# A change to a kernel

A Trainium2 kernel in raw Bass. Each change is traced through the code before it is run; then its result is given, and at the end why.

## The inputs

From the reference program:

~~~python
kernel_name = 'mk_gnn_resnorm_d4_gnn_r32_227a7b'
~~~

The reference program's inputs, by name, type and shape:

~~~text
x: float32 [3125, 64]
src: int32 [103125]
dst: int32 [103125]
edge_attr_64: float32 [103125, 64]
edge_type_4: int32 [103125]
edge_weight: float32 [103125]
L0_gnn_W_Q: float32 [2, 4, 8, 64, 8]
L0_gnn_W_K: float32 [2, 4, 8, 64, 8]
L0_gnn_W_V: float32 [2, 4, 8, 64, 8]
L0_gnn_W_concat: float32 [2, 4, 64, 64]
L0_gnn_sem_w: float32 [2, 64]
L0_gnn_sem_b: float32 [2]
L0_gnn_W_self: float32 [2, 64, 64]
L0_gnn_ln_g: float32 [2, 64]
L0_gnn_ln_b: float32 [2, 64]
L1_gnn_weight: float32 [64, 64]
L1_gnn_bias: float32 [64]
L2_gnn_M_W: float32 [64, 128]
L2_gnn_M_b: float32 [64]
L2_gnn_U_W: float32 [64, 128]
L2_gnn_U_b: float32 [64]
L3_gnn_W1: float32 [64, 64]
L3_gnn_a_src1: float32 [64]
L3_gnn_a_dst1: float32 [64]
L3_gnn_b1: float32 [64]
L3_gnn_W2: float32 [64, 64]
L3_gnn_a_src2: float32 [64]
L3_gnn_a_dst2: float32 [64]
L3_gnn_b2: float32 [64]
~~~

## The kernel

This version passes the check below. Parts that the changes do not touch are left out, as marked.

~~~python
from contextlib import ExitStack
import concourse.bass as bass
from concourse import mybir
P = 128
N = 3125
NB = -(-N // P)
NPAD = NB * P
LAST = N - (NB - 1) * P
E = 103125
C = 64
R = 4
H = 8
D = C // H
EC = 808
HALF = 4
DEPTH = 4
TURN = DEPTH * HALF
ETURN = 2 * HALF
PAIR = 2
PAIRS = (E - NB) // (PAIR * P) + NB
NC = -(-PAIRS * PAIR // TURN) * TURN
TURNS = NC // TURN
CP = NC + TURN
NPK = CP // HALF
ROWS = P * CP
META = 8
ROWW = C + META
(M_REL, M_SRC, M_DLO, M_TYPE, M_WEIGHT, M_SROW, M_SLO, M_SPARE) = range(META)
NOWHERE = 1 << 20
NOBODY = 200.0
SROWW = C + 1
TW = 2 * C
GW = C + 2
UC = C * 0 + 73
BANK = 512
BIG = 1.0e30
assert P * EC >= E and EC % ETURN == 0 and NPAD >= N
F32 = mybir.dt.float32
BF16 = mybir.dt.bfloat16
I32 = mybir.dt.int32
# ... lines 41 to 43 left out
IN_RANGE = "worked out on the chip from 25 blocks, so it is below that"
def psum_column(b):
    return b // 7 * BANK + b % 7 * UC
class Stage:
# ... lines 48 to 52 left out
    def __exit__(self, *a):
        said = self.ctx.__exit__(*a)
        if self.sems and a[0] is None:
            self.nc.clear_and_free_semaphores(self.sems)
            self.nc.all_engine_barrier()
        return said
    def sb(self, name, shape, dt=F32):
        return self.ctx.enter_context(self.nc.sbuf_tensor(f"{self.name}_{name}", shape, dt))
    def ps(self, name, shape, dt=F32):
        return self.ctx.enter_context(self.nc.psum_tensor(f"{self.name}_ps_{name}", shape, dt))
    def sem(self, name):
        self.sems.append(self.nc.alloc_semaphore(f"{self.name}_sem_{name}"))
        return self.sems[-1]
    def block(self):
        return self.ctx.enter_context(self.nc.Block())
def chain(engine, sem):
    count = [0]
    def link(instruction):
        count[0] += 1
        instruction.then_inc(sem, 1)
        engine.wait_ge(sem, count[0])
    return link
def wide(ap, n):
    return ap.unsqueeze(len(ap.shape)).to_broadcast([*ap.shape, n])
def load_constants(nc, g, src):
    with Stage(nc, "load") as s:
        loaded = s.sem("loaded")
        block = s.block()
        @block.sync
        def _(sp):
            n = 0
            for to, of in src:
                sp.dma_start(to, of).then_inc(loaded, 16)
                n += 16
            sp.wait_ge(loaded, n)
        @block.vector
        def _(dve):
            nc.vector.memset(g.ones[:, :], 1.0)
            nc.vector.memset(g.zeros[:, :], 0.0)
            nc.vector.memset(g.fill[:, :, :], 0.0)
def fill_tables(nc, g):
    with Stage(nc, "fill") as s:
        block = s.block()
        @block.vector
        def _(dve):
            nc.vector.memset(g.fill[:, :, C + M_DLO:C + M_DLO + 1], NOBODY)
            nc.vector.memset(g.fill[:, :, C + M_SLO:C + M_SLO + 1], NOBODY)
            nc.vector.memset(g.fill[:, :, C + M_SROW:C + M_SROW + 1].bitcast(I32), NOWHERE)
            nc.vector.memset(g.sfill[:, :, 0:C], 0.0)
            nc.vector.memset(g.sfill[:, :, C:C + 1], NOBODY)
# ... lines 103 to 143 stand in the diff
            sp.dma_start(g.slots.rearrange("(p n u) w -> p n (u w)", p=P, n=n),
                         g.fill[:, :, :].rearrange("p u w -> p (u w)").unsqueeze(1)
                         .to_broadcast([P, n, TURN * ROWW])).then_inc(filled, 16)
            sp.dma_start(g.sslots.rearrange("(p n u) w -> p n (u w)", p=P, n=n),
# ... lines 148 to 241 stand in the diff
    with Stage(nc, "scatter") as s:
        chan = [s.sb(f"chan{h}", [C, HALF * P]) for h in range(2)]
        row = [s.sb(f"row{h}", [P, HALF, ROWW]) for h in range(2)]
        to = [s.sb(f"to{h}", [P, HALF], I32) for h in range(2)]
        ps = [s.ps(f"msg{h}", [P, HALF, C]) for h in range(2)]
        chan_ready = [s.sem(f"chan_ready{h}") for h in range(2)]
        msg_ready = s.sem("msg_ready")
        row_ready = s.sem("row_ready")
        scattered = [s.sem(f"scattered{h}") for h in range(2)]
        row_free = s.sem("row_free")
        opened = s.sem("opened")
        block = s.block()
        @block.sync
        def _(sp):
            sp.sem_inc(row_free, 2)
            with sp.Fori(0, EC // ETURN) as i:
                for h in range(2):
                    sp.wait_ge(msg_ready, 2 * i + h + 1)
                    sp.dma_start(chan[h][:, :], g.attr[:, bass.ds(i * (ETURN * P) + h * HALF * P, HALF * P)]
                                 ).then_inc(chan_ready[h], 16)
        @block.scalar
        def _(act):
            with act.Fori(0, EC // ETURN) as i:
                for h in range(2):
                    act.wait_ge(scattered[h], 16 * HALF * i + 16 * HALF)
                    act.sem_inc(row_free, 1)
        @block.tensor
        def _(pe):
            pe.sem_inc(msg_ready, 2)
            with pe.Fori(0, EC // ETURN) as i:
                for h in range(2):
                    pe.wait_ge(chan_ready[h], 16 * i + 16)
                    pe.wait_ge(row_ready, 2 * i + h + 1)
                    for c in range(HALF):
                        last = nc.tensor.matmul(ps[h][:, c, :], chan[h][:, c * P:(c + 1) * P], g.w_msg_edge[:, :],
                                                start=True, stop=True)
                    last.then_inc(msg_ready, 1)
        @block.vector
        def _(dve):
            dve.sem_inc(row_ready, 2)
            with dve.Fori(0, EC // ETURN) as i:
                for h in range(2):
                    k = 2 * i + h
                    at = i * ETURN + h * HALF
                    dve.wait_ge(msg_ready, k + 3)
                    dve.wait_ge(row_free, k + 1)
                    nc.vector.tensor_tensor(row[h][:, :, 0:C], ps[h][:, :, :],
                                            g.b_msg[:, :].unsqueeze(1).to_broadcast([P, HALF, C]), ALU.add)
                    nc.vector.tensor_copy(row[h][:, :, C:ROWW], g.meta0[:, bass.ds(at, HALF), :])
                    nc.vector.tensor_copy(to[h][:, :], g.row0[:, bass.ds(at, HALF)]).then_inc(row_ready, 1)
        @block.gpsimd
        def _(pool):
            with pool.Fori(0, EC // ETURN) as i:
                for h in range(2):
                    pool.wait_ge(row_ready, 2 * i + h + 3)
                    pool.sem_inc(opened, 1)
                    for c in range(HALF):
                        pool.indirect_dma_start(g.slots, bass.IndirectOffsetOnAxis(ap=to[h][:, c:c + 1], axis=0),
                                                row[h][:, c, :], None, bounds_check=ROWS - 1, oob_is_err=False
                                                ).then_inc(scattered[h], 16)
            for h in range(2):
                pool.wait_ge(scattered[h], 16 * HALF * (EC // ETURN))
def load_meta(nc, g):
    with Stage(nc, "meta") as s:
        loaded = s.sem("loaded")
        block = s.block()
        @block.sync
        def _(sp):
            rows = g.slots.rearrange("(p n) w -> p n w", p=P)
            sp.dma_start(g.meta[:, :, :], rows[:, :, C:ROWW]).then_inc(loaded, 16)
            sp.wait_ge(loaded, 16)
    with Stage(nc, "mask") as s:
        block = s.block()
        @block.vector
        def _(dve):
            for r in range(R):
                nc.vector.tensor_scalar(g.mask[:, :, r], g.meta[:, :, M_TYPE], float(r), None, ALU.is_equal)
def node_product(nc, g, name, src, width, weight, outs):
    GROUP = 5
    units = [(b, o) for b in range(GROUP) for o in outs]
    U = len(units)
    with Stage(nc, name) as s:
        rows = s.sb("rows", [P, GROUP, width])
        cols = s.sb("cols", [width, GROUP, P])
        ps_t = s.ps("t", [width, GROUP, P])
        ps = [s.ps(f"p{j}", [P, BANK]) for j in range(4)]
# ... lines 328 to 333 left out
        block = s.block()
        @block.vector
        def _(dve):
            with dve.Fori(0, NB // GROUP) as i:
                dve.wait_ge(turned, i + 1)
                nc.vector.tensor_copy(rows[:, :, :], src[:, bass.ds(i * GROUP, GROUP), :]).then_inc(rows_ready, 1)
        @block.tensor
        def _(pe):
            pe.sem_inc(turned, 1)
            with pe.Fori(0, NB // GROUP) as i:
                pe.wait_ge(rows_ready, i + 1)
                pe.wait_ge(cols_ready, i + 1)
                pe.sem_inc(opened, 1)
                for b in range(GROUP):
                    last = nc.tensor.transpose(ps_t[:, b, :], rows[:, b, :], g.ident[:, :])
                last.then_inc(turned, 1)
                pe.wait_ge(cols_ready, i + 2)
                for u, (b, (c0, c1, to)) in enumerate(units):
                    before = u - 4 if u >= 4 else max(v for v in range(U) if v % 4 == u % 4) - U if U > u else 0
                    pe.wait_ge(taken, i * U + before + 1 + U)
                    nc.tensor.matmul(ps[u % 4][:, 0:c1 - c0], cols[:, b, :], weight[:, c0:c1],
                                     start=True, stop=True).then_inc(product, 1)
        @block.scalar
        def _(act):
            act.sem_inc(cols_ready, 1)
            act.sem_inc(taken, U)
            with act.Fori(0, NB // GROUP) as i:
                act.wait_ge(turned, i + 2)
                nc.scalar.copy(cols[:, :, :], ps_t[:, :, :]).then_inc(cols_ready, 1)
                for u, (b, (c0, c1, to)) in enumerate(units):
                    act.wait_ge(product, i * U + u + 1)
                    nc.scalar.copy(to[:, bass.ds(i * GROUP + b, 1), :], ps[u % 4][:, 0:c1 - c0].unsqueeze(1)
# ... lines 366 to 371 left out
def two_blocks(nc, engine, packed, k, shift, top):
    word = engine.value_load(packed[0:1, bass.ds(k, 1)])
    return [nc.s_assert_within((word >> (shift * j)) & ((1 << shift) - 1), 0, top,
                               skip_runtime_bounds_check_because=IN_RANGE) for j in range(2)]
def relation_products(nc, g, l):
    with Stage(nc, f"rel{l}") as s:
# ... lines 378 to 383 left out
        block = s.block()
        @block.sync
        def _(sp):
            rows = g.rel_table.rearrange("(r b p) w -> r p b w", r=R, p=P)
            for r in range(R):
                sp.dma_start(rows[r], kv[:, :, r * TW:(r + 1) * TW]).then_inc(written, 16)
            sp.wait_ge(written, 16 * R)
        @block.vector
        def _(dve):
            link = chain(dve, step)
            link(nc.vector.tensor_scalar(q[:, :, :], q[:, :, :], float(D) ** -0.5, None, ALU.mult))
            split_bf16(nc, link, [g.q_split[:, j, :, :] for j in range(3)], q[:, :, :], q[:, :, :])
def relation_pass(nc, g, l):
    W = R * C + R * H
    BY_DVE = 1
    AHEAD = DEPTH - 1
    with Stage(nc, f"relpass{l}") as s:
        idx = [s.sb(f"idx{h}", [P, HALF], I32) for h in range(DEPTH)]
# ... lines 402 to 409 left out
        ps_t = [s.ps(f"t{h}", [P, HALF, 2 * P], BF16) for h in range(2)]
        ps_q = [s.ps(f"q{h}", [P, HALF, R * C]) for h in range(2)]
        ps_s = [s.ps(f"s{j}", [P, BANK]) for j in range(2)]
# ... lines 413 to 428 left out
        block = s.block()
        @block.gpsimd
        def _(pool):
            with pool.Fori(0, TURNS) as i:
                for h in range(DEPTH):
# ... lines 434 to 436 left out
                    pool.sem_inc(opened, 1)
                    for c in range(HALF):
                        pool.indirect_dma_start(row[h][:, c, :], None, g.rel_table,
                                                bass.IndirectOffsetOnAxis(ap=idx[h][:, c:c + 1], axis=0)
                                                ).then_inc(gathered[h], 16)
        @block.scalar
        def _(act):
# ... lines 444 to 446 left out
            act.sem_inc(hot_t_ready, 2)
            act.sem_inc(hot_ready, 2)
            act.sem_inc(value_ready, DEPTH)
            take(0, 0)
            take(1, 1)
            with act.Fori(0, TURNS) as i:
                for h in range(DEPTH):
# ... lines 454 to 458 left out
                    for c in range(HALF):
                        for r in range(0 if c < HALF - BY_DVE else 1, R):
                            last = nc.scalar.mul(val[p][:, c, r * C:(r + 1) * C], row[h][:, c, C:TW],
                                                 g.mask[:, bass.ds(i * TURN + h * HALF + c, 1), r])
                    last.then_inc(value_ready, 1)
# ... lines 464 to 466 left out
        def _(pe):
            def turn(h, k):
                pe.wait_ge(hot_b_ready, k + 3)
                pe.wait_ge(hot_t_ready, k + 1)
                for c in range(HALF):
                    last = nc.tensor.transpose(ps_t[h % 2][:, c, 0:P], hot_b[h][:, c, :], g.ident_b[:, :])
                last.then_inc(turned, 1)
            def query(p, k, b):
                pe.wait_ge(hot_t_ready, k + 3)
                pe.wait_ge(query_used, k + 1)
                for c in range(HALF):
                    for j in range(3):
                        last = nc.tensor.matmul(ps_q[p][:, c, :], hot_t[p][:, c, :],
                                                g.q_split[:, j, bass.ds(b[c // PAIR], 1), :].squeeze(1),
                                                start=(j == 0), stop=(j == 2))
                last.then_inc(query_ready, 1)
            pe.sem_inc(turned, 2)
            pe.sem_inc(query_ready, 2)
            pe.sem_inc(summed, 1)
            for j in range(2):
                last = nc.tensor.matmul(ps_s[j][:, :], g.zeros[:, 0:P], g.zeros[:, :], start=True, stop=True)
            last.then_inc(summed, 1)
            turn(0, 0)
            turn(1, 1)
            query(0, 0, two_blocks(nc, pe, g.blk_dst, 1, 5, NB - 1))
            with pe.Fori(0, TURNS) as i:
                for h in range(DEPTH):
# ... lines 494 to 501 left out
                    for c in range(HALF):
                        last = nc.tensor.matmul(ps_s[c // PAIR][:, 0:W], hot[p][:, c, :], val[p][:, c, :],
                                                start=(c % PAIR == 0), stop=(c % PAIR == PAIR - 1))
                    last.then_inc(summed, 1)
        @block.vector
        def _(dve):
            def hots(h, at, chunks):
                for c in chunks:
                    last = nc.vector.tensor_scalar(hot_b[h][:, c, :], g.iota_b[:, :],
                                                   g.meta[:, bass.ds(at + c, 1), M_DLO], None, ALU.is_equal)
                return last
            def stage(h, at):
                gather_idx(nc, g, idx, h, at, M_REL).then_inc(idx_ready, 1)
            def add(j, b):
                to = g.acc[:, bass.ds(b, 1), :].squeeze(1)
                return nc.vector.tensor_tensor(to, ps_s[j][:, 0:W], to, ALU.add)
            dve.sem_inc(hot_b_ready, 2)
            dve.sem_inc(query_used, 2)
# ... lines 520 to 524 left out
            with dve.Fori(0, TURNS) as i:
                for h in range(DEPTH):
# ... lines 527 to 548 left out
                    nc.vector.tensor_tensor(en_m[:, :, :].rearrange("p c (r h) -> p (c r) h", r=R),
                                            en[:, :, :].rearrange("p c (r h) -> p (c r) h", r=R),
                                            wide(g.mask[:, bass.ds(at, HALF), :].rearrange("p c r -> p (c r)"), H),
                                            ALU.mult).then_inc(masked, 1)
                    hots(ahead, at_ahead, [HALF - 2])
                    dve.wait_ge(masked, k + 1)
                    nc.vector.scalar_tensor_tensor(val[p][:, :, R * C:W], en_m[:, :, :], 0.01, en_m[:, :, :],
                                                   ALU.mult, ALU.max).then_inc(energy_ready, 1)
# ... lines 557 to 569 left out
def layer_norm(nc, g, name, y, affine=None):
    with Stage(nc, name) as s:
# ... lines 572 to 576 left out
        block = s.block()
        @block.scalar
        def _(act):
            act.wait_ge(var_ready, 1)
            nc.scalar.activation(mean[:, :], mean[:, :], ACT.Sqrt).then_inc(sd_ready, 1)
        @block.vector
        def _(dve):
# ... lines 584 to 589 left out
            nc.vector.tensor_scalar(mean[:, :], mean[:, :], 1.0 / C, 1e-5, ALU.mult, ALU.add).then_inc(var_ready, 1)
# ... lines 591 to 597 left out
def relation_nodes(nc, g, l):
    RH = R * H
    with Stage(nc, f"relnode{l}") as s:
# ... lines 601 to 603 left out
        diag = s.sb("diag", [RH, RH])
# ... lines 605 to 609 left out
        with Stage(nc, f"alpha{l}") as a:
# ... lines 611 to 624 left out
            def _(pe):
                pe.wait_ge(part_ready, 1)
                nc.tensor.transpose(ps_a[0:RH, 0:P], part[:, :], g.ident[:, :]).then_inc(turned, 1)
                pe.wait_ge(diag_ready, 1)
                nc.tensor.matmul(ps_b[:, 0:RH], g.ones[0:RH, :], diag[:, :], start=True, stop=True).then_inc(shift_ready, 1)
                pe.wait_ge(sums_ready, 1)
                nc.tensor.matmul(ps_c[:, 0:RH], g.ones[:, :], part[:, :], start=True, stop=True).then_inc(total, 1)
            @block.scalar
            def _(act):
                act.wait_ge(shifted, 1)
                nc.scalar.activation(en[:, :, :], en[:, :, :], ACT.Exp).then_inc(exps, 1)
# ... lines 636 to 670 left out
            def _(act):
                act.wait_ge(shifted, 1)
                nc.scalar.activation(score[:, :, :], score[:, :, :], ACT.Exp).then_inc(exps, 1)
                act.wait_ge(sum_ready, 1)
                nc.scalar.activation(g.own[:, :, :], g.own[:, :, :], ACT.Gelu).then_inc(gelu, 1)
# ... lines 676 to 699 left out
        block = s.block()
        @block.vector
        def _(dve):
            nc.vector.tensor_tensor(g.x[:, :, :], g.x[:, :, :], g.h[:, :, :], ALU.add)
    layer_norm(nc, g, name + "_ln", g.x)
    with Stage(nc, name + "_next") as s:
        block = s.block()
        @block.vector
        def _(dve):
            nc.vector.tensor_copy(g.h[:, :, :], g.x[:, :, :])
# ... lines 710 to 714 left out
def weigh_pass(nc, g):
    with Stage(nc, "weigh") as s:
        split = s.sb("split", [P, 3, NB, C], BF16)
        to = [s.sb(f"to{h}", [P, HALF], I32) for h in range(DEPTH)]
# ... lines 719 to 732 left out
        block = s.block()
        @block.sync
        def _(sp):
            sp.sem_inc(row_free, DEPTH)
            with sp.Fori(0, TURNS) as i:
                for h in range(DEPTH):
                    sp.wait_ge(scattered[h], 16 * HALF * i + 16 * HALF)
                    sp.sem_inc(row_free, 1)
        @block.gpsimd
        def _(pool):
            with pool.Fori(0, TURNS) as i:
                for h in range(DEPTH):
                    pool.wait_ge(row_ready, DEPTH * i + h + 3)
                    pool.sem_inc(opened, 1)
# ... lines 747 to 753 left out
        def _(act):
            act.sem_inc(hot_t_ready, 2)
            with act.Fori(0, TURNS) as i:
                for h in range(DEPTH):
                    k, p = DEPTH * i + h, h % 2
                    act.wait_ge(turned, k + 3)
                    act.wait_ge(found, k + 1)
                    nc.scalar.copy(hot_t[p][:, :, :], ps_t[p][:, :, 0:P]).then_inc(hot_t_ready, 1)
        @block.tensor
        def _(pe):
            def turn(p, k):
                pe.wait_ge(hot_b_ready, k + 1)
                pe.wait_ge(hot_t_ready, k + 1)
                for c in range(HALF):
                    last = nc.tensor.transpose(ps_t[p][:, c, 0:P], hot_b[p][:, c, :], g.ident_b[:, :])
                last.then_inc(turned, 1)
            pe.sem_inc(turned, 2)
            pe.sem_inc(found, 2)
            turn(0, 0)
            with pe.Fori(0, TURNS) as i:
                for h in range(DEPTH):
# ... lines 775 to 779 left out
                    for c in range(HALF):
                        for j in range(3):
                            last = nc.tensor.matmul(ps_x[p][:, c, 0:C], hot_t[p][:, c, :],
                                                    split[:, j, bass.ds(b[c // PAIR], 1), :].squeeze(1),
                                                    start=(j == 0), stop=(j == 2))
                    last.then_inc(found, 1)
        @block.vector
        def _(dve):
            def hots(p, at, k):
                dve.wait_ge(turned, k + 1)
                one_hot(nc, g, hot_b[p][:, :, :], at, M_DLO).then_inc(hot_b_ready, 1)
            dve.sem_inc(row_ready, 2)
            hots(0, 0, 0)
            with dve.Fori(0, TURNS) as i:
                for h in range(DEPTH):
# ... lines 795 to 802 left out
                    gather_idx(nc, g, to, h, at, M_SROW).then_inc(row_ready, 1)
# ... lines 804 to 807 left out
        block = s.block()
        @block.vector
        def _(dve):
            link = chain(dve, step)
            link(nc.vector.tensor_copy(rest[:], of[:]))
            split_bf16(nc, link, [split[:, j] for j in range(3)], rest[:], rest[:])
def open_sums(nc, pe, g, ps_sum):
    for j in range(4):
        last = nc.tensor.matmul(ps_sum[:, j * BANK:(j + 1) * BANK], g.zeros[:, 0:P], g.zeros[:, :],
                                start=True, stop=True, skip_group_check=True)
    return last
def add_sums(nc, pe, ps_sum, col, hot, val, width):
    for c in range(HALF):
        last = nc.tensor.matmul(ps_sum[:, bass.ds(col[c // PAIR], width)], hot[:, c, :], val[:, c, :],
# ... lines 822 to 825 left out
        block = s.block()
        @block.vector
        def _(dve):
            for j in range(-(-NB // 7)):
                n = min(7, NB - 7 * j)
                nc.vector.tensor_copy(out[:, 7 * j:7 * j + n, 0:width],
                                      ps_sum[:, j * BANK:j * BANK + n * UC].rearrange("p (b w) -> p b w", w=UC)
                                      [:, :, 0:width])
def stream_sum_pass(nc, g, name, slots, width, columns, node, weight, out):
    with Stage(nc, name) as s:
        LOAD = 2 * HALF
        RING = 4
# ... lines 838 to 840 left out
        rows_ready = [s.sem(f"rows_ready{h}") for h in range(RING)]
        hot_ready = s.sem("hot_ready")
        summed = s.sem("summed")
        src = slots.rearrange("(p n) w -> p n w", p=P)
# ... lines 845 to 847 left out
        with Stage(nc, name + "_block") as t:
            block = t.block()
            @block.sync
            def _(sp):
                with sp.Fori(0, loops) as i:
                    for h in range(RING):
                        sp.wait_ge(summed, 2 * RING * i + 2 * h + 2)
                        sp.dma_start(rows[h][:, :, :], src[:, bass.ds((RING * i + h) * LOAD, LOAD), :]
                                     ).then_inc(rows_ready[h], 16)
            @block.vector
            def _(dve):
                with dve.Fori(0, loops) as i:
                    for n, (h, q) in enumerate(steps):
# ... lines 861 to 863 left out
                        dve.wait_ge(summed, k + 2 * RING - 3)
                        for c in range(HALF):
                            where = node(rows[h], q * HALF + c, at + c)
                            if weight is None:
                                last = nc.vector.tensor_scalar(hot[n % 4][:, c, :], g.iota[:, :], where, None,
                                                               ALU.is_equal)
                            else:
                                last = nc.vector.tensor_scalar(hot[n % 4][:, c, :], g.iota[:, :], where,
                                                               weight(at + c), ALU.is_equal, ALU.mult)
                        last.then_inc(hot_ready, 1)
            @block.tensor
            def _(pe):
                packed = g.col_src if weight is None else g.col_dst
                pe.sem_inc(summed, 2 * RING - 1)
# ... lines 878 to 887 left out
def message_pass(nc, g, out):
    with Stage(nc, "message") as s:
# ... lines 890 to 892 left out
        both = [s.sb(f"both{h}", [P, HALF, C]) for h in range(2)]
# ... lines 894 to 904 left out
        with Stage(nc, "message_block") as t:
            block = t.block()
            @block.sync
            def _(sp):
                src = g.slots.rearrange("(p n) w -> p n w", p=P)
                with sp.Fori(0, TURNS) as i:
                    for h in range(DEPTH):
                        sp.wait_ge(both_ready, DEPTH * i + h + 1)
                        sp.dma_start(own[h][:, :, :], src[:, bass.ds(i * TURN + h * HALF, HALF), 0:C]
                                     ).then_inc(own_ready[h], 16)
            @block.gpsimd
            def _(pool):
                with pool.Fori(0, TURNS) as i:
                    for h in range(DEPTH):
                        pool.wait_ge(idx_ready, DEPTH * i + h + 1)
                        pool.sem_inc(opened, 1)
# ... lines 921 to 925 left out
            def _(dve):
                dve.sem_inc(both_ready, DEPTH)
                for h in range(DEPTH):
                    gather_idx(nc, g, idx, h, h * HALF, M_SRC).then_inc(idx_ready, 1)
                with dve.Fori(0, TURNS) as i:
                    for h in range(DEPTH):
# ... lines 932 to 934 left out
                        one_hot(nc, g, hot[h % 2][:, :, :], at, M_DLO).then_inc(hot_ready, 1)
# ... lines 936 to 940 left out
                        gather_idx(nc, g, idx, h, at + TURN, M_SRC).then_inc(idx_ready, 1)
            @block.scalar
            def _(act):
                act.sem_inc(val_ready, 2)
                with act.Fori(0, TURNS) as i:
                    for h in range(DEPTH):
                        k = DEPTH * i + h
                        act.wait_ge(both_ready, k + 1 + DEPTH)
                        act.wait_ge(summed, k + 1)
                        nc.scalar.activation(val[h % 2][:, :, :], both[h % 2][:, :, :], ACT.Relu).then_inc(val_ready, 1)
            @block.tensor
            def _(pe):
                pe.sem_inc(summed, 1)
# ... lines 954 to 962 left out
def gat_max_pass(nc, g, l):
    with Stage(nc, f"gatmax{l}") as s:
# ... lines 965 to 967 left out
        far = [s.sb(f"far{h}", [P, HALF, P]) for h in range(2)]
# ... lines 969 to 972 left out
        ps = [s.ps(f"t{h}", [P, HALF, P]) for h in range(2)]
# ... lines 974 to 987 left out
        block = s.block()
        to = g.gat_rows.rearrange("(p n) w -> p n w", p=P)
        @block.sync
        def _(sp):
            with sp.Fori(0, TURNS) as i:
                for h in range(DEPTH):
                    sp.wait_ge(gathered[h], 16 * HALF * i + 16 * HALF)
                    sp.dma_start(to[:, bass.ds(i * TURN + h * HALF, HALF), :], row[h][:, :, :]).then_inc(stored[h], 16)
            for h in range(DEPTH):
                sp.wait_ge(stored[h], 16 * TURNS)
        @block.scalar
        def _(act):
            def measure(h, p, k):
                act.wait_ge(idx_ready, k + 1)
                act.wait_ge(score_ready, k + 1)
                for c in range(HALF):
                    last = nc.scalar.activation(far[p][:, c, :], g.iota[:, :], ACT.Abs, bias=dlo[h][:, c:c + 1],
                                                scale=-1.0)
# ... lines 1006 to 1026 left out
        def _(pe):
            def turn(p):
                for c in range(HALF):
                    last = nc.tensor.transpose(ps[p][:, c, :], score[p][:, c, :], g.ident[:, :])
# ... lines 1031 to 1040 left out
        def _(dve):
# ... lines 1042 to 1046 left out
            def lift(j, b):
                to = g.top[:, bass.ds(b, 1)]
# ... lines 1049 to 1056 left out
            with dve.Fori(0, TURNS) as i:
                before = two_blocks(nc, dve, g.blk_dst, DEPTH * i, 5, NB - 1)
                b = two_blocks(nc, dve, g.blk_dst, DEPTH * i + 1, 5, NB - 1)
                for h in range(DEPTH):
# ... lines 1061 to 1067 left out
                    for c in range(HALF):
                        last = nc.vector.tensor_scalar(score[p][:, c, :], g.iota[:, :], dlo[h][:, c:c + 1],
# ... lines 1070 to 1085 left out
                    before, b = b, after
# ... lines 1087 to 1093 left out
def look_up(nc, g, b, dlo, nodes, to, junk):
    for c in range(HALF):
        last = nc.vector.scalar_tensor_tensor(junk[:, c, :], g.iota[:, :], dlo[:, c:c + 1],
# ... lines 1097 to 1099 left out
def spread_nodes(nc, g, name, of, to):
    with Stage(nc, name) as s:
        by_block = s.sb("by_block", [NB, P])
        ps = s.ps("turn", [NB, P])
# ... lines 1104 to 1106 left out
        block = s.block()
        @block.tensor
        def _(pe):
            nc.tensor.transpose(ps[:, :], of, g.ident[:, :]).then_inc(turned, 1)
        @block.vector
        def _(dve):
            dve.wait_ge(turned, 1)
            nc.vector.tensor_copy(by_block[:, :], ps[:, :]).then_inc(taken, 1)
        @block.sync
        def _(sp):
            sp.wait_ge(taken, 1)
            sp.dma_start(g.node_row, by_block[:, :]).then_inc(moved, 16)
            sp.wait_ge(moved, 16)
            sp.dma_start(to[:, :, :], g.node_row.unsqueeze(0).to_broadcast([P, NB, P])).then_inc(moved, 16)
            sp.wait_ge(moved, 32)
def gat_sum_pass(nc, g, l, out):
    with Stage(nc, f"gatleaky{l}") as s:
        step = s.sem("step")
        block = s.block()
        @block.vector
        def _(dve):
            nc.vector.scalar_tensor_tensor(g.edge_leaky[:, 0:NC], g.edge_score[:, 0:NC], 0.2, g.edge_score[:, 0:NC],
                                           ALU.mult, ALU.max)
            nc.vector.memset(g.edge_leaky[:, NC:CP], 0.0)
    with Stage(nc, f"gatsum{l}") as s:
        RING = 8
# ... lines 1133 to 1135 left out
        ONES = 2
# ... lines 1137 to 1139 left out
        far = [s.sb(f"far{h}", [P, ONES, P]) for h in range(2)]
# ... lines 1141 to 1156 left out
        src = g.gat_rows.rearrange("(p n) w -> p n w", p=P)
        with Stage(nc, f"gatsum{l}_block") as t:
            block = t.block()
            @block.sync
            def _(sp):
                with sp.Fori(0, loops) as i:
                    for h in range(LOADS):
                        sp.wait_ge(summed, RING * i + 2 * h + 2)
                        sp.dma_start(rows[h][:, :, :], src[:, bass.ds((LOADS * i + h) * LOAD, LOAD), :]
                                     ).then_inc(rows_ready[h], 16)
# ... lines 1167 to 1210 left out
            def _(act):
# ... lines 1212 to 1216 left out
                with act.Fori(0, loops) as i:
                    for n in range(RING):
# ... lines 1219 to 1221 left out
                        for c in range(ONES):
                            last = nc.scalar.activation(far[n % 2][:, c, :], g.iota[:, :], ACT.Abs,
# ... lines 1224 to 1259 left out
        block = s.block()
        @block.scalar
        def _(act):
            act.wait_ge(square, 1)
            nc.scalar.activation(norm[:, :], norm[:, :], ACT.Sqrt).then_inc(root, 1)
# ... lines 1265 to 1278 left out
        block = s.block()
        @block.sync
        def _(sp):
            sp.dma_start(table.rearrange("(b p) w -> p b w", p=P), rows[:, :, :]).then_inc(stored, 16)
            sp.wait_ge(stored, 16)
# ... lines 1284 to 1292 left out
            def _(dve):
                nc.vector.tensor_copy(pair[:, :, 0:C], g.h[:, :, :])
        node_product(nc, g, "msgu", pair, 2 * C, g.w_upd, [(0, C, g.h)])
        step = s.sem("step")
        block = s.block()
        @block.vector
        def _(dve):
            link = chain(dve, step)
            link(nc.vector.tensor_tensor(g.h[:, :, :], g.h[:, :, :], g.b_upd.unsqueeze(1).to_broadcast([P, NB, C]),
                                         ALU.add))
            link(nc.vector.tensor_scalar(g.h[:, :, :], g.h[:, :, :], 0.0, None, ALU.max))
# ... lines 1304 to 1307 left out
        both = s.sb("both", [P, 2, NB])
# ... lines 1309 to 1334 left out
            def _(dve):
                link = chain(dve, step)
                def leaky(to, a, b):
                    link(nc.vector.tensor_tensor(tmp[:, :, 0], a, b, ALU.add))
                    link(nc.vector.scalar_tensor_tensor(to, tmp[:, :, 0], 0.2, tmp[:, :, 0], ALU.mult, ALU.max))
                leaky(both[:, 1, :], g.top[:, :], both[:, 0, :])
                leaky(self_e[:, :], table[:, :, C + 1], both[:, 0, :])
# ... lines 1342 to 1346 left out
            def _(dve):
                nc.vector.tensor_tensor(self_e[:, :], self_e[:, :], both[:, 1, :], ALU.subtract).then_inc(exp_in, 1)
            @block.scalar
            def _(act):
                act.wait_ge(exp_in, 1)
                nc.scalar.activation(self_e[:, :], self_e[:, :], ACT.Exp)
        gat_sum_pass(nc, g, l, agg)
        step = s.sem("step")
        block = s.block()
# ... lines 1356 to 1372 left out
def build(nc, d, out, stop=None):
    g = Held()
    ctx = ExitStack()
    with ctx:
        def sb(name, shape, dt=F32):
            return ctx.enter_context(nc.sbuf_tensor(name, shape, dt))
# ... lines 1379 to 1382 left out
        g.blk_dst = sb("blk_dst", [1, 1 + NPK], I32)
        g.col_dst = sb("col_dst", [1, 1 + NPK], I32)
        g.blk_src = sb("blk_src", [1, 1 + NPK], I32)
        g.col_src = sb("col_src", [1, 1 + NPK], I32)
        g.ident = sb("ident", [P, P])
        g.iota = sb("iota", [P, P])
        g.before = sb("before", [P, P])
# ... lines 1390 to 1392 left out
        g.zeros = sb("zeros", [P, BANK])
        g.ones = sb("ones", [P, P])
        g.pair_slot = sb("pair_slot", [NB, CP // PAIR])
# ... lines 1396 to 1451 left out
        with ExitStack() as relations:
# ... lines 1453 to 1456 left out
            for l in range(2):
                with nc.sbuf_tensor(f"acc{l}", [P, NB, R * C + R * H], F32) as acc:
# ... lines 1459 to 1484 left out
        block = s.block()
        @block.sync
        def _(sp):
            full = (NB - 1) * P
            sp.dma_start(out[0:full, :].rearrange("(b p) c -> p b c", p=P), what[:, 0:NB - 1, :]).then_inc(stored, 16)
            sp.dma_start(out[full:N, :], what[0:LAST, NB - 1, :]).then_inc(stored, 16)
            sp.wait_ge(stored, 32)
# ... lines 1492 to 1547 left out
~~~

## The check

Each version is built for the chip and then run in the instruction-level simulator with its race detector on. The run must end, and the outputs must be finite and agree with the reference within bounds. A version can fail by a data race, a semaphore race, a deadlock, NaN or inf, wrong values, a read of memory that it has not written, or a refusal by the build. The simulator fills memory that was never written with NaN and refuses most reads of bytes that still belong to an earlier tile.

## Change 1, to the kernel above

~~~diff
--- before.py
+++ after.py
@@ -103,41 +103,55 @@
             nc.vector.tensor_copy(g.ident_b[:, :], g.ident[:, :])
             nc.vector.tensor_copy(g.iota_b[:, :], g.iota[:, :])
 def route(nc, g):
+    RING = 5
+    PLACE = (0, 1, 0, 1, 2)
+    KEYS = range(2)
     with Stage(nc, "route") as s:
+        two = lambda name, shape, dt=F32: [s.sb(f"{name}{k}", shape, dt) for k in KEYS]
         hi_i = s.sb("hi_i", [P, EC], I32)
-        hi = s.sb("hi", [P, EC])
         lo_i = s.sb("lo_i", [P, EC], I32)
-        eq = s.sb("eq", [P, EC])
-        cum = s.sb("cum", [P, EC])
-        hit = s.sb("hit", [P, EC])
-        rank = s.sb("rank", [P, EC])
+        hi = two("hi", [P, EC])
         ones = s.sb("ones", [P, EC])
-        cnt = s.sb("cnt", [P, 32])
-        base = s.sb("base", [P, 32])
-        padded = s.sb("padded", [NB, 1])
-        padded_i = s.sb("padded_i", [NB, 1], I32)
-        start = s.sb("start", [NB, 1])
-        diag = s.sb("diag", [NB, NB])
-        begun = s.sb("begun", [NB, CP // PAIR])
+        far = [s.sb(f"far{r}", [P, EC]) for r in range(3)]
+        eq = [s.sb(f"eq{r}", [P, EC]) for r in range(RING)]
+        cum = [s.sb(f"cum{r}", [P, EC]) for r in range(RING)]
+        hit = [s.sb(f"hit{r}", [P, EC]) for r in range(RING)]
+        cnt = two("cnt", [P, 32])
+        base = two("base", [P, 32])
+        padded_i = two("padded_i", [NB, 1], I32)
+        padded = two("padded", [NB, 1])
+        start = two("start", [NB, 1])
+        diag = two("diag", [NB, NB])
+        begun = two("begun", [NB, CP // PAIR])
         blk = s.sb("blk", [1, CP // PAIR])
         bank_no = s.sb("bank_no", [1, CP // PAIR])
         col = s.sb("col", [1, CP // PAIR])
-        ps_tot = s.ps("tot", [NB, 1])
-        ps_start = s.ps("start", [NB, 1])
+        ps_tot = s.ps("tot", [NB, 2])
         ps_base = s.ps("base", [P, NB])
+        ps_start = s.ps("start", [NB, 2])
         ps_blk = s.ps("blk", [1, CP // PAIR])
+        ps_rank = [s.ps(f"rank{k}", [P, 2 * BANK]) for k in KEYS]
         filled = s.sem("filled")
         step = s.sem("step")
-        loop = [s.sem(f"loop{j}") for j in range(4)]
+        keyed = s.sem("keyed")
+        tallied = s.sem("tallied")
         counted = s.sem("counted")
         totals = s.sem("totals")
         rounded = s.sem("rounded")
         started = s.sem("started")
         diagonal = s.sem("diagonal")
         based = s.sem("based")
+        based_taken = s.sem("based_taken")
         begun_ready = s.sem("begun_ready")
         blocks = s.sem("blocks")
-        block = s.block()
+        blocks_taken = s.sem("blocks_taken")
+        measured = s.sem("measured")
+        eq_ready = s.sem("eq_ready")
+        scanned = s.sem("scanned")
+        hit_ready = s.sem("hit_ready")
+        ranked = s.sem("ranked")
+        block = s.block()
+        pieces = [(0, BANK), (BANK, EC)]
         @block.sync
         def _(sp):
             n = CP // TURN
@@ -148,94 +162,146 @@
                          g.sfill[:, :, :].rearrange("p u w -> p (u w)").unsqueeze(1)
                          .to_broadcast([P, n, TURN * SROWW])).then_inc(filled, 16)
             sp.wait_ge(filled, 32)
+        @block.scalar
+        def _(act):
+            act.sem_inc(measured, 2)
+            act.sem_inc(eq_ready, 2)
+            for k in KEYS:
+                act.wait_ge(keyed, k + 1)
+                with act.Fori(0, NB // RING) as i:
+                    for r in range(RING):
+                        b, j = i * RING + r, i * RING + (k * NB + r)
+                        act.wait_ge(eq_ready, j + 1)
+                        nc.scalar.activation(far[PLACE[r]][:, :], hi[k][:, :], ACT.Abs, bias=g.iota[:, bass.ds(b, 1)],
+                                             scale=-1.0).then_inc(measured, 1)
+                        act.wait_ge(measured, j + 3)
+                        act.wait_ge(hit_ready, j + 1)
+                        nc.scalar.activation(eq[r][:, :], far[PLACE[r]][:, :], ACT.Relu, bias=g.ones[:, 0:1],
+                                             scale=-1.0).then_inc(eq_ready, 1)
         @block.tensor
         def _(pe):
-            for k in range(2):
+            pe.sem_inc(ranked, RING)
+            for k in KEYS:
+                for c0, c1 in pieces:
+                    nc.tensor.matmul(ps_rank[k][:, c0:c1], g.zeros[:, 0:P], g.zeros[:, 0:c1 - c0],
+                                     start=True, stop=True, skip_group_check=True)
+            for k in KEYS:
                 pe.wait_ge(counted, k + 1)
-                nc.tensor.matmul(ps_tot[:, :], cnt[:, 0:NB], g.ones[:, 0:1],
+                nc.tensor.matmul(ps_tot[:, k:k + 1], cnt[k][:, 0:NB], g.ones[:, 0:1],
                                  start=True, stop=True).then_inc(totals, 1)
+            for k in KEYS:
                 pe.wait_ge(rounded, k + 1)
-                nc.tensor.matmul(ps_start[:, :], g.before[0:NB, 0:NB], padded[:, :],
+                nc.tensor.matmul(ps_start[:, k:k + 1], g.before[0:NB, 0:NB], padded[k][:, :],
                                  start=True, stop=True).then_inc(started, 1)
+            for k in KEYS:
                 pe.wait_ge(diagonal, k + 1)
-                nc.tensor.matmul(ps_base[:, :], g.before[:, :], cnt[:, 0:NB], start=True, stop=False)
-                nc.tensor.matmul(ps_base[:, :], g.ones[0:NB, :], diag[:, :],
+                if k > 0:
+                    pe.wait_ge(based_taken, k)
+                nc.tensor.matmul(ps_base[:, :], g.before[:, :], cnt[k][:, 0:NB], start=True, stop=False)
+                nc.tensor.matmul(ps_base[:, :], g.ones[0:NB, :], diag[k][:, :],
                                  start=False, stop=True).then_inc(based, 1)
+            for k in KEYS:
+                if k > 0:
+                    pe.wait_ge(blocks_taken, k)
                 pe.wait_ge(begun_ready, k + 1)
-                nc.tensor.matmul(ps_blk[:, :], g.ones[0:NB, 0:1], begun[:, :],
+                nc.tensor.matmul(ps_blk[:, :], g.ones[0:NB, 0:1], begun[k][:, :],
                                  start=True, stop=True).then_inc(blocks, 1)
+                with pe.Fori(0, NB // RING) as i:
+                    for r in range(RING):
+                        pe.wait_ge(hit_ready, i * RING + (k * NB + r + 1 + RING))
+                        for c0, c1 in pieces:
+                            last = nc.tensor.matmul(ps_rank[k][:, c0:c1], g.ident[:, :], hit[r][:, c0:c1],
+                                                    start=False, stop=True, skip_group_check=True)
+                        last.then_inc(ranked, 1)
         @block.vector
         def _(dve):
             link = chain(dve, step)
+            dve.sem_inc(tallied, RING)
+            dve.sem_inc(hit_ready, RING)
+            plan = [(g.dst_i, g.blk_dst, g.col_dst, M_DLO, None), (g.src_i, g.blk_src, g.col_src, M_SLO, M_SROW)]
             link(nc.vector.memset(ones[:, :], 1.0))
-            plan = [(g.dst_i, g.blk_dst, g.col_dst, M_DLO, None), (g.src_i, g.blk_src, g.col_src, M_SLO, M_SROW)]
             for k, (key, blk_out, col_out, m_lo, m_row) in enumerate(plan):
                 link(nc.vector.tensor_scalar(hi_i[:, :], key[:, :], 7, None, ALU.logical_shift_right))
-                link(nc.vector.tensor_copy(hi[:, :], hi_i[:, :]))
-                link(nc.vector.scalar_tensor_tensor(hi[:, :], g.absent[:, :], 100.0, hi[:, :], ALU.mult, ALU.add))
+                link(nc.vector.tensor_copy(hi[k][:, :], hi_i[:, :]))
+                link(nc.vector.scalar_tensor_tensor(hi[k][:, :], g.absent[:, :], 100.0, hi[k][:, :], ALU.mult, ALU.add))
+                dve.sem_inc(keyed, 1)
                 link(nc.vector.tensor_scalar(lo_i[:, :], key[:, :], P - 1, None, ALU.bitwise_and))
                 link(nc.vector.tensor_copy(g.meta0[:, :, m_lo], lo_i[:, :]))
-                link(nc.vector.memset(rank[:, :], 0.0))
-                with dve.Fori(0, NB) as b:
-                    at = b + k * NB
-                    nc.vector.tensor_scalar(eq[:, :], hi[:, :], g.iota[:, bass.ds(b, 1)], None,
-                                            ALU.is_equal).then_inc(loop[0], 1)
-                    dve.wait_ge(loop[0], at + 1)
-                    nc.vector.tensor_tensor_scan(cum[:, :], ones[:, :], eq[:, :], 0.0,
-                                                 ALU.mult, ALU.add).then_inc(loop[1], 1)
-                    dve.wait_ge(loop[1], at + 1)
-                    nc.vector.scalar_tensor_tensor(hit[:, :], cum[:, :], -1.0, eq[:, :],
-                                                   ALU.add, ALU.mult).then_inc(loop[2], 1)
-                    nc.vector.tensor_copy(cnt[:, bass.ds(b, 1)], cum[:, EC - 1:EC])
-                    dve.wait_ge(loop[2], b + 2 * k * NB + 1)
-                    nc.vector.tensor_tensor(rank[:, :], rank[:, :], hit[:, :], ALU.add).then_inc(loop[3], 1)
-                    dve.wait_ge(loop[3], b + 2 * k * NB + 1)
-                dve.engine_nop().then_inc(counted, 1)
-                dve.wait_ge(totals, k + 1)
-                link(nc.vector.tensor_scalar(padded_i[:, :], ps_tot[:, :], float(PAIR * P - 1), None, ALU.add))
-                link(nc.vector.tensor_scalar(padded_i[:, :], padded_i[:, :], 8, 8,
+            for k in KEYS:
+                with dve.Fori(0, NB // RING) as i:
+                    for r in range(RING):
+                        b, j = i * RING + r, i * RING + (k * NB + r)
+                        dve.wait_ge(tallied, j + 1)
+                        nc.vector.scalar_tensor_tensor(cum[r][:, :], hi[k][:, :], g.iota[:, bass.ds(b, 1)], ones[:, :],
+                                                       ALU.is_equal, ALU.mult, accum_out=cnt[k][:, bass.ds(b, 1)]
+                                                       ).then_inc(tallied, 1)
+                dve.wait_ge(tallied, (k + 1) * NB + RING)
+                dve.sem_inc(counted, 1)
+            dve.wait_ge(totals, 2)
+            for k in KEYS:
+                link(nc.vector.tensor_scalar(padded_i[k][:, :], ps_tot[:, k:k + 1], float(PAIR * P - 1), None, ALU.add))
+                link(nc.vector.tensor_scalar(padded_i[k][:, :], padded_i[k][:, :], 8, 8,
                                              ALU.logical_shift_right, ALU.logical_shift_left))
-                nc.vector.tensor_copy(padded[:, :], padded_i[:, :]).then_inc(rounded, 1)
-                dve.wait_ge(started, k + 1)
-                link(nc.vector.tensor_copy(start[:, :], ps_start[:, :]))
-                nc.vector.tensor_scalar(diag[:, :], g.ident[0:NB, 0:NB], start[:, 0:1], None,
+                nc.vector.tensor_copy(padded[k][:, :], padded_i[k][:, :]).then_inc(rounded, 1)
+            dve.wait_ge(started, 2)
+            for k in KEYS:
+                link(nc.vector.tensor_copy(start[k][:, :], ps_start[:, k:k + 1]))
+                nc.vector.tensor_scalar(diag[k][:, :], g.ident[0:NB, 0:NB], start[k][:, 0:1], None,
                                         ALU.mult).then_inc(diagonal, 1)
-                nc.vector.tensor_scalar(begun[:, :], g.pair_slot[:, :], start[:, 0:1], None,
+                nc.vector.tensor_scalar(begun[k][:, :], g.pair_slot[:, :], start[k][:, 0:1], None,
                                         ALU.is_ge).then_inc(begun_ready, 1)
+            for k in KEYS:
                 dve.wait_ge(based, k + 1)
-                link(nc.vector.tensor_copy(base[:, 0:NB], ps_base[:, :]))
-                with dve.Fori(0, NB) as b:
-                    nc.vector.tensor_scalar(hit[:, :], hi[:, :], g.iota[:, bass.ds(b, 1)], base[:, bass.ds(b, 1)],
-                                            ALU.is_equal, ALU.mult).then_inc(loop[2], 1)
-                    dve.wait_ge(loop[2], b + (2 * k + 1) * NB + 1)
-                    nc.vector.tensor_tensor(rank[:, :], rank[:, :], hit[:, :], ALU.add).then_inc(loop[3], 1)
-                    dve.wait_ge(loop[3], b + (2 * k + 1) * NB + 1)
-                link(nc.vector.tensor_copy(hi_i[:, :], rank[:, :]))
-                link(nc.vector.tensor_scalar(lo_i[:, :], hi_i[:, :], P - 1, None, ALU.bitwise_and))
-                link(nc.vector.tensor_scalar(hi_i[:, :], hi_i[:, :], 7, None, ALU.logical_shift_right))
-                link(nc.vector.tensor_copy(eq[:, :], lo_i[:, :]))
-                link(nc.vector.tensor_copy(cum[:, :], hi_i[:, :]))
-                link(nc.vector.scalar_tensor_tensor(hit[:, :], eq[:, :], float(CP), cum[:, :], ALU.mult, ALU.add))
-                to = g.row0[:, :] if m_row is None else g.meta0[:, :, m_row].bitcast(I32)
-                link(nc.vector.scalar_tensor_tensor(to, g.absent[:, :], float(NOWHERE), hit[:, :], ALU.mult, ALU.add))
+                nc.vector.tensor_scalar(base[k][:, 0:NB], ps_base[:, :], -1.0, None, ALU.add).then_inc(based_taken, 1)
+            dve.wait_ge(based_taken, 2)
+            for k, (key, blk_out, col_out, m_lo, m_row) in enumerate(plan):
+                with dve.Fori(0, NB // RING) as i:
+                    def scan(r):
+                        j = i * RING + (k * NB + r)
+                        dve.wait_ge(eq_ready, j + 3)
+                        dve.wait_ge(hit_ready, j + 1)
+                        nc.vector.tensor_tensor_scan(cum[r][:, :], ones[:, :], eq[r][:, :], 0.0,
+                                                     ALU.mult, ALU.add).then_inc(scanned, 1)
+                    def place(r):
+                        b, j = i * RING + r, i * RING + (k * NB + r)
+                        dve.wait_ge(scanned, j + 1)
+                        dve.wait_ge(ranked, j + 1)
+                        nc.vector.scalar_tensor_tensor(hit[r][:, :], cum[r][:, :], base[k][:, bass.ds(b, 1)],
+                                                       eq[r][:, :], ALU.add, ALU.mult).then_inc(hit_ready, 1)
+                    scan(0)
+                    for r in range(1, RING):
+                        scan(r)
+                        place(r - 1)
+                    place(RING - 1)
                 dve.wait_ge(blocks, k + 1)
-                link(nc.vector.tensor_scalar(blk[:, :], ps_blk[:, :], -1.0, None, ALU.add))
+                nc.vector.tensor_scalar(blk[:, :], ps_blk[:, :], -1.0, None, ALU.add).then_inc(blocks_taken, 1)
+                dve.wait_ge(blocks_taken, k + 1)
                 link(nc.vector.tensor_scalar(bank_no[:, :], blk[:, :], 7.0, None, ALU.is_ge))
                 for edge in (14.0, 21.0):
                     link(nc.vector.scalar_tensor_tensor(bank_no[:, :], blk[:, :], edge, bank_no[:, :], ALU.is_ge, ALU.add))
                 link(nc.vector.tensor_scalar(bank_no[:, :], bank_no[:, :], float(BANK - 7 * UC), None, ALU.mult))
                 link(nc.vector.scalar_tensor_tensor(col[:, :], blk[:, :], float(UC), bank_no[:, :], ALU.mult, ALU.add))
                 for of, to, shift in ((blk, blk_out, 5), (col, col_out, 12)):
-                    two = of[:, :].rearrange("a (h j) -> a h j", j=PAIR)
+                    both = of[:, :].rearrange("a (h j) -> a h j", j=PAIR)
                     link(nc.vector.memset(to[:, 0:1], 0))
-                    link(nc.vector.scalar_tensor_tensor(to[:, 1:1 + NPK], two[:, :, 1], float(1 << shift), two[:, :, 0],
-                                                        ALU.mult, ALU.add))
-            link(nc.vector.tensor_copy(eq[:, :], g.typ_i[:, :]))
-            link(nc.vector.tensor_copy(g.meta0[:, :, M_TYPE], eq[:, :]))
-            link(nc.vector.tensor_copy(cum[:, :], g.src_i[:, :]))
-            link(nc.vector.scalar_tensor_tensor(g.meta0[:, :, M_REL].bitcast(I32), eq[:, :], float(NPAD), cum[:, :],
+                    link(nc.vector.scalar_tensor_tensor(to[:, 1:1 + NPK], both[:, :, 1], float(1 << shift),
+                                                        both[:, :, 0], ALU.mult, ALU.add))
+                dve.wait_ge(ranked, (k + 1) * NB + RING)
+                link(nc.vector.tensor_copy(hi_i[:, :], ps_rank[k][:, 0:EC]))
+                link(nc.vector.tensor_scalar(lo_i[:, :], hi_i[:, :], P - 1, None, ALU.bitwise_and))
+                link(nc.vector.tensor_scalar(hi_i[:, :], hi_i[:, :], 7, None, ALU.logical_shift_right))
+                chunk = hi[k]
+                link(nc.vector.tensor_copy(chunk[:, :], hi_i[:, :]))
+                link(nc.vector.scalar_tensor_tensor(chunk[:, :], lo_i[:, :], float(CP), chunk[:, :], ALU.mult, ALU.add))
+                to = g.row0[:, :] if m_row is None else g.meta0[:, :, m_row].bitcast(I32)
+                link(nc.vector.scalar_tensor_tensor(to, g.absent[:, :], float(NOWHERE), chunk[:, :], ALU.mult, ALU.add))
+            typ, src = cum[0], cum[1]
+            link(nc.vector.tensor_copy(typ[:, :], g.typ_i[:, :]))
+            link(nc.vector.tensor_copy(g.meta0[:, :, M_TYPE], typ[:, :]))
+            link(nc.vector.tensor_copy(src[:, :], g.src_i[:, :]))
+            link(nc.vector.scalar_tensor_tensor(g.meta0[:, :, M_REL].bitcast(I32), typ[:, :], float(NPAD), src[:, :],
                                                 ALU.mult, ALU.add))
-            link(nc.vector.tensor_copy(g.meta0[:, :, M_SRC].bitcast(I32), cum[:, :]))
+            link(nc.vector.tensor_copy(g.meta0[:, :, M_SRC].bitcast(I32), src[:, :]))
             link(nc.vector.tensor_copy(g.meta0[:, :, M_WEIGHT], g.weight0[:, :]))
             link(nc.vector.memset(g.meta0[:, :, M_SPARE:M_SPARE + 1], 0.0))
 def scatter_edges(nc, g):
~~~

### Trace

1. The diff, hunk by hunk.
- Hunk 1: adds `RING = 5` and `PLACE`. `hi`, `cnt`, `base`, `padded`, `start`, `diag` and `begun` get one copy per key; `far` ×3 and `eq`, `cum`, `hit` ×5 are new rings; `ps_tot` and `ps_start` become `[NB, 2]`; `ps_rank` ×2 of `[P, 1024]` is new; `loop` gives way to nine new semaphores.
- Hunk 2, ScalarE: a new block builds `eq` by Abs then Relu (`keyed`, `measured`, `eq_ready`, `hit_ready`).
- Hunk 2, TensorE: zeroes `ps_rank`, runs each stage for both keys, accumulates `hit[r]` into `ps_rank[k]` (`ranked`).
- Hunk 2, VectorE: counts by `accum_out`, scans and places in a ring, reads the rank from PSUM, reuses `hi[k]`, `cum[0]`, `cum[1]`.

2. Space. PAIRS = 402 + 25 = 427, NC = 864, CP = 880, so `ps_blk` holds 440 fp32 = 1760 B, one bank. With a bank for each of `ps_tot`, `ps_base`, `ps_start`, `ps_blk` and two for each `ps_rank`, the count is 4 + 4 = 8, which is all banks and no more. The placement rule of `psum_tensor` is not printed. In SBUF the `[P, 808]` tiles go from 8 to 23, that is 74,336 B, up 48,480 B. The long-lived allocations are left out, so the total cannot be formed.

3. ScalarE ring. `measured` and `eq_ready` start at 2. Can Abs j overwrite a `far` slot that a Relu still reads? `wait_ge(eq_ready, j + 1)` means Relu j−2 has finished.
- j=2 writes far0, last read at j=0: needs 3, given by Relu 0.
- j=4 writes far2, first use.
- j=5 writes far0, last read at j=2: needs 6, Relu 3 done.
- j=49 writes far2, last read at j=44: needs 50, Relu 47 done.
The shortest reuse distance is 2 and the wait covers it. `wait_ge(measured, j + 3)` is Abs j itself. `hi[k]` is read only after `keyed`, which VectorE raises after the `link` wait on the last write of `hi[k]`.

4. Can Relu j overwrite `eq[r]` early? `hit_ready` starts at 5, and `wait_ge(hit_ready, j + 1)` means place j−5 has finished. For j=5 that is 6, place 0; for j=25 it is 26, place 20, slot 0; for j=49 it is 50, place 44. Place j−5 itself waited on `scanned`, so both readers of the slot are done. The value is relu(1 − |b − hi|): 1 at equality and 0 elsewhere for integer `hi`; absent edges sit at 100 or more and give 0.

5. Counting. `tallied` starts at 5; `wait_ge(tallied, j + 1)` orders the rewrite of `cum[r]` after tally j−5. After the loop the wait is 30, then 55, which are the full counts, and only then does `counted` rise. `cnt[k][:, 0:25]` is fully written and only `0:NB` is read. `cnt` is fp32, so the int32 refusal for accumulator reads, stated in the Trainium skill's page "DVE: scalar operands, raw-bit mode, write accounting and state across instructions", does not apply. How the builder reduces into `accum_out` is not printed; a sum along the 808 columns equals the old `cum[:, EC - 1]`.

6. Small PSUM tiles. Both columns of `ps_tot` share a bank. The second `start=True` clears bits, not data, and nothing accumulates there. VectorE reads only after `wait_ge(totals, 2)`, and `ps_start` only after `wait_ge(started, 2)`, so no read meets a write in the bank. `ps_base` for k=1 waits `based_taken` ≥ 1, and its read waits `based` ≥ 2. `ps_blk` for k=1 waits `blocks_taken` ≥ 1, raised by the read of k=0. `base[k]` is read by place after `wait_ge(based_taken, 2)`.

7. Scan and place. Scan j needs `eq_ready` ≥ j+3 (Relu j) and `hit_ready` ≥ j+1 (place j−5 has read `cum[r]`); the first scans follow the wait for `tallied` 55. Place j needs `scanned` ≥ j+1 and `ranked` ≥ j+1; `ranked` starts at 5, so matmul pair j−5 has read `hit[r]`. TensorE trip j waits `hit_ready` ≥ j+6: 6 at j=0, 31 at j=25, 55 at j=49, each being place j. The increment sits on the second piece; the Trainium skill's page "TensorE: Matmul & The Clock Gate" states that matmuls start and end in program order, so the first piece is done as well.

8. Is there a cycle? The VectorE order is scan 0, scan 1, place 0, …, scan 4, place 3, place 4. Scan 5 needs Relu 5, which needs place 0, issued earlier. At the key change TensorE stops at `blocks_taken` ≥ 1 after its 25 trips. VectorE's k=0 loop needs `ranked` ≤ 25, then `blocks` ≥ 1, which was issued before TensorE's loop, and it raises `blocks_taken` before `wait_ge(ranked, 30)`. The final wait is 55 = 5 + 50. Each start value is a `sem_inc` issued ahead of the same engine's later increments, so every wait has one meeting point.

9. Accumulation in `ps_rank`. The pieces are columns 0:512 and 512:808, one per bank, 512 and 296 wide; `g.zeros` has 512 columns. The zero matmuls with `start=True` write all 128 partitions and set the bits on those columns. Later `start=True` matmuls target the other four tensors. The `start=False` matmuls therefore add. The sum is Σ (cum + base − 1)·eq, the same as the old (cum − 1)·eq + base·eq, with one non-zero term per element, below 880·128 = 112,640 and so inside 2^24. Columns 808:1024 are neither written nor read.

10. Reading the rank. `tensor_copy(hi_i, ps_rank[k][:, 0:EC])` follows `wait_ge(ranked, 30)` or 55. During the k=0 read TensorE can write only `ps_blk`, because `ps_rank[1]` needs `hit_ready` ≥ 31, which VectorE gives later. The read spans two banks; the Trainium skill's page "Advanced Engine Details and Errata" says trn2 permits that in one instruction.

11. Reuse of `hi[k]` as `chunk`. Could ScalarE still be reading `hi[0]`? The chain runs Abs 24 → `measured` 27 → Relu 24 → `eq_ready` 27 → scan 24 → place 24 → `hit_ready` 30 → matmul → `ranked` 30 → the write. ScalarE is by then on `hi[1]`. `lo_i` enters as an int32 SBUF operand of at most 127, converted to fp32; 127·880 + 879 stays exact. `typ` and `src` overwrite `cum[0]` and `cum[1]` after `ranked` 55, beyond places 45 and 46. `blk` is read after `wait_ge(blocks_taken, k + 1)`, and its earlier readers are linked.

12. Weighing. No race, cycle, unwritten read or changed value follows from the printed lines. The riskiest new accesses are the rewrite of `eq[r]`, closed by `act.wait_ge(hit_ready, j + 1)`, and the overwrite of `hi[k]`, closed by `dve.wait_ge(ranked, (k + 1) * NB + RING)`. What remains open is a build refusal: the SBUF total, PSUM filled to eight banks, and register-offset `accum_out` and bias operands. The version is expected to pass.

Verdict before the run: it passes the check (chance of passing: 76 in 100).

### Result

The version passed the check.

## Why change 1 passed

A near version failed with a data race:

~~~text
PsumBankConflict: PSUM bank conflict (core 0): DVE READ(route_ps_tot) and the earlier PE WRITE(route_ps_tot) both use PSUM bank 0, partitions 0-31, and nothing orders them: the earlier instruction is PE instruction #6 and engine DVE is only synchronized with PE instructions through #5.
Prior Instruction I-293 :  PE Matmult wait:S[route_sem_counted]>=2 out=[dt.float32@route_ps_tot_set+1:[[2, 25], [1, 1]]] in=[dt.float32@ones_set:[[128, 128], [1, 1]], dt.float32@route_cnt1_set:[[32, 128], [1, 25]]] start_tensor_calc=True stop_tensor_calc=True tile_size=(128, 32) tile_position=(0, 0)  update:S[route_sem_totals]++1
[cut]
~~~

From that version to this one:

~~~diff
--- before.py
+++ after.py
@@ -238,12 +238,12 @@
                 dve.wait_ge(tallied, (k + 1) * NB + RING)
                 dve.sem_inc(counted, 1)
+            dve.wait_ge(totals, 2)
             for k in KEYS:
-                dve.wait_ge(totals, k + 1)
                 link(nc.vector.tensor_scalar(padded_i[k][:, :], ps_tot[:, k:k + 1], float(PAIR * P - 1), None, ALU.add))
                 link(nc.vector.tensor_scalar(padded_i[k][:, :], padded_i[k][:, :], 8, 8,
                                              ALU.logical_shift_right, ALU.logical_shift_left))
                 nc.vector.tensor_copy(padded[k][:, :], padded_i[k][:, :]).then_inc(rounded, 1)
+            dve.wait_ge(started, 2)
             for k in KEYS:
-                dve.wait_ge(started, k + 1)
                 link(nc.vector.tensor_copy(start[k][:, :], ps_start[:, k:k + 1]))
                 nc.vector.tensor_scalar(diag[k][:, :], g.ident[0:NB, 0:NB], start[k][:, 0:1], None,
~~~

The weak place is `ps_tot`, now `[NB, 2]`: both keys' columns lie in one bank and one quadrant. The Trainium skill's page "PSUM — Partial Sum Buffer" gives the rule: two engines in one bank and quadrant at the same time collide even at different addresses, and colliding reads mostly return wrong data.

VectorE raises `counted` to 2 before its first read of `ps_tot`, so TensorE is free to write column 1. `dve.wait_ge(totals, 2)` holds both reads until both matmuls have finished.

The near version had `dve.wait_ge(totals, k + 1)`, so the k=0 read waited for one matmul only. The message names the unordered write: I-293, `wait:S[route_sem_counted]>=2`, output `route_ps_tot_set+1`, PE instruction #6, with VectorE synchronized through #5. That fits four zeroing matmuls followed by the two totals. Message and page agree.

The original kernel has that same per-key wait. There `counted` reached 2 only after the linked k=0 read of `ps_tot`.

`dve.wait_ge(started, 2)` guards `ps_start` the same way: the column 1 matmul waits only for `rounded` 2, raised just before the reads. No run of a version lacking only that line is shown; the message names only `ps_tot`. The simulator pass settles nothing about the chip.

The trace in hindsight. Step 6 decided it: it saw both columns of `ps_tot` sharing a bank and closed the risk with `wait_ge(totals, 2)` and `wait_ge(started, 2)`. Step 12 ranked `eq[r]` and `hi[k]` as riskiest and omitted these waits; the near version failed at the first of them.

Step 2 rested on left-out allocations and an unprinted PSUM placement rule. Step 5 guessed that `accum_out` sums. Step 9 assumed the other four PSUM tensors share no bank with `ps_rank`.

The result settles, for the build and simulator, the SBUF fit, the PSUM fit, the register-offset `accum_out` and bias operands, and the counts.

To carry over. When per-key results are packed as columns of one PSUM tensor and the producer is released for the next key early, check that the reader's wait covers every matmul that can still write that bank and quadrant, not just the column being read.
